# A change to a kernel

A Trainium2 kernel in raw Bass for eight cores. Each change is traced through the code before it is run; then its result is given, and at the end why.

## The inputs

From the reference program:

~~~python
kernel_name = 'mk_seq_preln_d1_jaxref_1024_941ef7'
def setup_inputs(seed: int = 0):
    np.random.seed(seed)
    _w = jnp.asarray
    def _L0_attn_setup():
        import jax, jax.numpy as jnp
        import numpy as np
        INF_APPROX = 1e+30
        ROTARY_BASE = 10000.0
        D_HEAD = 128
        def _rope(x, base=ROTARY_BASE):
            _, length, _, width = x.shape
            half = width // 2
            positions = jnp.arange(length, dtype=x.dtype)
            dims = jnp.arange(half, dtype=x.dtype)
            ang_freqs = jnp.power(base, -dims / half)
            radians = positions[:, None] * ang_freqs[None, :]
            cos = jnp.cos(radians)[None, :, None, :]
            sin = jnp.sin(radians)[None, :, None, :]
            even, odd = jnp.split(x, 2, axis=-1)
            return jnp.concatenate([even * cos - odd * sin, even * sin + odd * cos], axis=-1)
        key = jax.random.key(seed)
        k1, k2, k3, k4, k5 = jax.random.split(key, 5)
        B, T, M, H, D = (2, 4096, 1024, 8, 128)
        n_layer = 24
        x = jax.random.normal(k1, (B, T, M), dtype=jnp.float32)
        std_qkv = M ** (-0.5)
        std_o = (M * 2 * n_layer) ** (-0.5)
        w_aq = jnp.zeros((M, H, D), dtype=jnp.float32)
        w_ak = std_qkv * jax.random.normal(k3, (M, H, D), dtype=jnp.float32)
        w_av = std_qkv * jax.random.normal(k4, (M, H, D), dtype=jnp.float32)
        w_ao = std_o * jax.random.normal(k5, (H, D, M), dtype=jnp.float32)
        return {'x': x, 'w_aq': w_aq, 'w_ak': w_ak, 'w_av': w_av, 'w_ao': w_ao}
    _L0_attn_in = _L0_attn_setup()
    def _L0_ffn_setup():
        import jax, jax.numpy as jnp
        import numpy as np
        D, H, E, K, S = (1024, 2048, 8, 2, 1)
        B, L = (4, 2048)
        key = jax.random.key(seed)
        ks = jax.random.split(key, 9)
        std = 0.02
        return {'x': jax.random.normal(ks[0], (B, L, D), dtype=jnp.float32), 'router_w': jax.random.normal(ks[1], (E, D), dtype=jnp.float32) * std, 'experts_bias': jnp.zeros((E,), dtype=jnp.float32), 'w1': jax.random.normal(ks[2], (E, D, H), dtype=jnp.float32) * std, 'w3': jax.random.normal(ks[3], (E, D, H), dtype=jnp.float32) * std, 'w2': jax.random.normal(ks[4], (E, H, D), dtype=jnp.float32) * std, 'sw1': jax.random.normal(ks[5], (S, D, H), dtype=jnp.float32) * std, 'sw3': jax.random.normal(ks[6], (S, D, H), dtype=jnp.float32) * std, 'sw2': jax.random.normal(ks[7], (S, H, D), dtype=jnp.float32) * std}
    _L0_ffn_in = _L0_ffn_setup()
    _d = {
        "L0_attn_x": _L0_attn_in["x"],
        "L0_attn_w_aq": _L0_attn_in["w_aq"],
        "L0_attn_w_ak": _L0_attn_in["w_ak"],
        "L0_attn_w_av": _L0_attn_in["w_av"],
        "L0_attn_w_ao": _L0_attn_in["w_ao"],
        "L0_ffn_router_w": _L0_ffn_in["router_w"],
        "L0_ffn_experts_bias": _L0_ffn_in["experts_bias"],
        "L0_ffn_w1": _L0_ffn_in["w1"],
        "L0_ffn_w3": _L0_ffn_in["w3"],
        "L0_ffn_w2": _L0_ffn_in["w2"],
        "L0_ffn_sw1": _L0_ffn_in["sw1"],
        "L0_ffn_sw3": _L0_ffn_in["sw3"],
        "L0_ffn_sw2": _L0_ffn_in["sw2"],
    }
    _x0 = _d["L0_attn_x"]
    _d["L0_attn_x"] = jax.random.normal(jax.random.fold_in(jax.random.key(seed), 1), (8, 2048, 1024), dtype=_x0.dtype)
    del _x0
    return _d
~~~

## The kernel

This version passes the check below. Parts that the changes do not touch are left out, as marked.

~~~python
import numpy as np
import ml_dtypes
import concourse.bass as bass
import concourse.mybir as mybir
from concourse.bass_utils import run_bass_kernel_spmd
from contextlib import ExitStack
F32 = mybir.dt.float32
BF16 = mybir.dt.bfloat16
I32 = mybir.dt.int32
AF = mybir.ActivationFunctionType
ALU = mybir.AluOpType
AX = mybir.AxisListType
T = 2048
DM = 1024
NH = 8
DH = 128
NE = 8
HF = 2048
KC = DM // 128
NTT = T // 128
NB = 39
NSH = NTT
NBLK = NSH + NB
NEG = -1e30
EPS = 1e-5
VP = 130
XR = 10
SKIP = 8192
def host_consts():
# ... lines 30 to 34 left out
    sn = np.concatenate([np.sin(rad), np.sin(rad)], 0)
    csn = np.concatenate([cs, sn], 1).astype(np.float32)
    r = np.arange(128)
    ident = np.eye(128)
    tri = np.where(r[:, None] > r[None, :], NEG, 0.0)
    rot = np.zeros((128, 128))
    rot[r[:64], r[:64] + 64] = -1.0
    rot[r[:64] + 64, r[:64]] = 1.0
    before = np.where(r[:, None] < r[None, :], 1.0, 0.0)
    cb = np.concatenate([ident, tri, rot.T, before, np.ones((128, 128))], 1).astype(ml_dtypes.bfloat16)
    row = np.concatenate([8.0 - np.arange(8), 128.0 * np.arange(16), np.arange(NB)])
    cf = np.concatenate([np.tile(row, (128, 1)), np.arange(2)[None, :] * 128 + r[:, None],
                         np.arange(8)[None, :] * 128 + r[:, None], np.full((128, 1), -0.5),
                         np.full((128, 1), 0.5)], 1).astype(np.float32)
    ci = (np.arange(NTT)[None, :] * 128 + r[:, None]).astype(np.int32)
    tb0 = np.zeros((NB * 128, 2), dtype=np.int32)
    tb0[:, 0] = T + np.tile(r, NB)
    return {"c_csn": csn, "c_b": np.ascontiguousarray(cb), "c_f": np.ascontiguousarray(cf),
            "c_i": np.ascontiguousarray(ci), "c_tb": tb0,
            "c_zf": np.zeros((128, DM), dtype=np.float32),
            "c_zb": np.zeros((128, DM), dtype=ml_dtypes.bfloat16)}
NCF = 8 + 16 + NB + 2 + 8 + 2
def build_nc():
    nc = bass.Bass("TRN2", target_bir_lowering=False)
    def inp(name, shape, dt):
        return nc.dram_tensor(name, shape, dt, kind="ExternalInput").ap()
    x_d = inp("x", [T, DM], F32)
    wq_d = inp("wq", [128, 8192], F32)
    wk_d = inp("wk", [128, 8192], F32)
    wv_d = inp("wv", [128, 8192], F32)
    wo_d = inp("wo", [128, 8192], F32)
    rw_d = inp("rw", [128, 64], F32)
    eb_d = inp("eb", [NE], F32)
    w13_d = inp("w13", [(NE + 1) * 2 * 128, 16384], F32)
    w2_d = inp("w2", [(NE + 1) * 8 * 128, 2048], F32)
    csn_d = inp("c_csn", [128, 2 * T], F32)
    cb_d = inp("c_b", [128, 640], BF16)
    cf_d = inp("c_f", [128, NCF], F32)
    ci_d = inp("c_i", [128, NTT], I32)
    tb0_d = inp("c_tb", [NB * 128, 2], I32)
    zf_d = inp("c_zf", [128, DM], F32)
    zb_d = inp("c_zb", [128, DM], BF16)
    out_d = nc.dram_tensor("out", [T + 128, DM], F32, kind="ExternalOutput").ap()
    w13b_d = nc.dram_tensor("w13b", [(NE - 1) * 2 * 128, 16384], BF16).ap()
    xn2_d = nc.dram_tensor("xn2", [T + 128, DM], BF16).ap()
    tb_d = nc.dram_tensor("tb", [NB * 128, 2], I32).ap()
    def sb(name, n, dt=BF16):
        return nc.alloc_sbuf_tensor(name, [128, n], dt)
    w13 = sb("w13s", 32768)
    w2v = sb("w2v", NTT * NH * VP)
    ot = sb("ot", 8 * T)
    wvo = sb("wvo", 8192)
    al = sb("al", 21504)
    xr_t = sb("xr", 3 * DM, F32)
    xn_t = sb("xn", 2 * DM)
    cb = sb("cb", 640)
    cf = sb("cf", NCF, F32)
    rwT = sb("rwT", 64)
    bias_rep = sb("bias_rep", 8, F32)
    stat = sb("stat", 4 * 12, F32)
    mv = sb("mv", 4 * 2, F32)
    lnp = sb("lnp", 4 * 3, F32)
    mxs = sb("mxs", 8, F32)
    negm = sb("negm", 2, F32)
    rl = sb("rl", 8, F32)
    lg = sb("lg", 128, F32)
    ci = sb("ci", NTT, I32)
    wvo_f = wvo[:, :].bitcast(F32)
    wvo_i = wvo[:, :].bitcast(I32)
    r_c, r_oh1, r_oh2 = (wvo_f[:, i * 128:(i + 1) * 128] for i in range(3))
    r_m = wvo_f[:, 384:480]
    r_e = wvo_f[:, 480:512]
    r_b = wvo_f[:, 512:512 + NB * 3]
    r_sel = wvo[:, 1280:1408]
    slot_i = wvo_i[:, 704:736]
    pk = wvo_i[:, 736:800]
    idx13 = wvo_i[:, 800:800 + NB * 2]
    idx2 = wvo_i[:, 960:960 + NB * 8]
    tbl = wvo_i[:, 1280:1280 + NB * 2]
    identb, trimask, rotm = cb[:, 0:128], cb[:, 128:256], cb[:, 256:384]
    beforem, onesm = cb[:, 384:512], cb[:, 512:640]
    w8 = cf[:, 0:8]
    thr = cf[:, 8:24]
    iob = cf[:, 24:24 + NB]
    pcol13 = cf[:, 24 + NB:26 + NB]
    pcol2 = cf[:, 26 + NB:34 + NB]
    mhalf = cf[:, 34 + NB:35 + NB]
    phalf = cf[:, 35 + NB:36 + NB]
    wq_s = w13[:, 0:8192]
    wk_s = w13[:, 8192:16384]
    xnT = w13[:, 16384:32768]
    va = w2v[:, :].rearrange("p (t h c) -> p t h c", t=NTT, h=NH)
    w2_s = w2v[:, 0:16384]
    def qk_s(h, which):
        o = (h % 2) * 4096 + which * 2048
        return al[:, o:o + 2048]
    cs_s = al[:, 8192:10240]
    sn_s = al[:, 10240:12288]
    pt = [al[:, 12288 + i * 512:12288 + (i + 1) * 512] for i in range(4)]
    qb = [al[:, 14336 + i * 512:14336 + (i + 1) * 512] for i in range(2)]
    sq = [al[:, 15360 + i * 512:15360 + (i + 1) * 512] for i in range(2)]
    obf = [al[:, 16384 + i * 512:16384 + (i + 1) * 512] for i in range(2)]
    alf = al[:, :].bitcast(F32)
    t1a = [alf[:, 8704 + i * 512:8704 + (i + 1) * 512] for i in range(2)]
    t1b = [alf[:, 9728 + i * 512:9728 + (i + 1) * 512] for i in range(2)]
    xn2T = [al[:, i * 1024:(i + 1) * 1024] for i in range(XR)]
    eo = [al[:, 10240 + i * 512:10240 + (i + 1) * 512] for i in range(4)]
    eoT = [al[:, 12288 + i * 2048:12288 + (i + 1) * 2048] for i in range(2)]
    slu = [al[:, 16384 + i * 512:16384 + (i + 1) * 512] for i in range(2)]
    yt = [alf[:, 8704 + i * 1024:8704 + (i + 1) * 1024] for i in range(2)]
    xr = [xr_t[:, i * DM:(i + 1) * DM] for i in range(3)]
    xn = [xn_t[:, i * DM:(i + 1) * DM] for i in range(2)]
    otf = ot[:, :].bitcast(F32)
    xl = [otf[:, i * DM:(i + 1) * DM] for i in range(8)]
    def xs_of(g):
        return xl[g % 8] if g < NTT else xr[g % 3]
    xrb = xr_t[:, :].bitcast(BF16)
    xgT = [xrb[:, i * 1024:(i + 1) * 1024] for i in range(2)]
    yt3 = yt + [xr[2]]
    def yt_of(n):
        return yt[n % 2] if n < NSH else yt3[(n - NSH) % 3]
    def yt_free(n):
        return n - 1 if n < NSH + 2 else n - 2
    ps = [nc.alloc_psum_tensor(f"ps{i}", [128, 512], F32).ap() for i in range(8)]
    psb = [p[:, :].bitcast(BF16) for p in ps]
    stack = ExitStack()
    nc._ch_stack = stack
    def sem(name):
        return stack.enter_context(nc.semaphore(name))
    ld_c = sem("ld_c")
    ld_ci = sem("ld_ci")
    ld_xl = [sem(f"ld_xl{i}") for i in range(8)]
    ld_w = [sem(f"ld_w{i}") for i in range(3)]
    ld_wo = sem("ld_wo")
    ld_tab = sem("ld_tab")
    ld_x = [sem(f"ld_x{i}") for i in range(3)]
    init_d = sem("init_d")
    st_x2 = [sem(f"st_x2{i}") for i in range(3)]
    st_xn = [sem(f"st_xn{i}") for i in range(2)]
    precast = sem("precast")
    ls13 = [sem(f"ls13_{i}") for i in range(4)]
    ls2 = [sem(f"ls2_{i}") for i in range(8)]
    l13 = [sem(f"l13_{i}") for i in range(2)]
    st_w = [sem(f"st_w{i}") for i in range(2)]
    cp_w = sem("cp_w")
    l2 = [sem(f"l2_{i}") for i in range(8)]
    ld_xg = [sem(f"ld_xg{i}") for i in range(2)]
    acc_y = sem("acc_y")
    sc_tb = sem("sc_tb")
    ld_tb = sem("ld_tb")
    vone = sem("vone")
    ln_st = sem("ln_st")
    ln_ag = sem("ln_ag")
    ln_pl = sem("ln_pl")
    xn_act = sem("xn_act")
    ln_tp = sem("ln_tp")
    ln_te = sem("ln_te")
    v_pe = sem("v_pe")
    v_evd = sem("v_evd")
    v_eva = sem("v_eva")
    pj_pe = sem("pj_pe")
    rp_qb = sem("rp_qb")
    rp_rot = sem("rp_rot")
    rp_cos = sem("rp_cos")
    rp_sin = sem("rp_sin")
    rp_out = sem("rp_out")
    sq_pl = sem("sq_pl")
    nm_pe = sem("nm_pe")
    mx_dve = sem("mx_dve")
    ng_pl = sem("ng_pl")
    sc_pe = sem("sc_pe")
    ex_act = sem("ex_act")
    pv_pe = sem("pv_pe")
    rl_dve = sem("rl_dve")
    o_ev = sem("o_ev")
    ot_pe = sem("ot_pe")
    ot_ev = sem("ot_ev")
    wo_pe = sem("wo_pe")
    x2_dve = sem("x2_dve")
    lg_pe = sem("lg_pe")
    lg_ev = sem("lg_ev")
    rt = sem("rt")
    rt_act = sem("rt_act")
    rt_pe = sem("rt_pe")
    a_pe = sem("a_pe")
    si_act = sem("si_act")
    eo_dve = sem("eo_dve")
    tp_pe = sem("tp_pe")
    te_dve = sem("te_dve")
    w2f_pe = sem("w2f_pe")
    y_act = sem("y_act")
    y_dve = sem("y_dve")
    xt_pe = sem("xt_pe")
    xt_act = sem("xt_act")
    RT_SEL = 15
    RT_SLOT = 37
    RT_IDX = 54
    def steps(h):
        s = 0
        for qc in range(4):
            for kt in range(4 * qc + 4):
                yield s, qc, kt
                s += 1
    QSTART = (0, 4, 12, 24)
    def sp_prog(e):
        e.dma_start(out=cb[:, :], in_=cb_d).then_inc(ld_c, 16)
        e.dma_start(out=cf[:, :], in_=cf_d).then_inc(ld_c, 16)
        for tt in range(NTT):
            if tt >= 8:
                e.wait_ge(xn_act, tt - 7)
            e.dma_start(out=xl[tt % 8], in_=x_d[tt * 128:(tt + 1) * 128, :]).then_inc(ld_xl[tt % 8], 16)
        e.dma_start(out=ci[:, :], in_=ci_d).then_inc(ld_ci, 16)
        e.dma_start(out=bias_rep[:, :],
                    in_=eb_d.rearrange("(a b) -> a b", a=1).broadcast_to([128, 8])).then_inc(ld_ci, 16)
        for g in range(NTT, NTT + 3):
            e.dma_start(out=xr[g % 3], in_=x_d[(g - 16) * 128:(g - 15) * 128, :]).then_inc(ld_x[g % 3], 16)
        e.dma_start(out=tb_d, in_=tb0_d).then_inc(init_d, 16)
        e.dma_start(out=xn2_d[T:T + 128, :], in_=zb_d).then_inc(init_d, 16)
        e.dma_start(out=out_d[T:T + 128, :], in_=zf_d).then_inc(init_d, 16)
        for tt in range(NTT):
            g = NTT + tt
            e.wait_ge(x2_dve, 2 * tt + 2)
            e.dma_start(out=out_d[tt * 128:(tt + 1) * 128, :], in_=xr[g % 3]).then_inc(st_x2[g % 3], 16)
            e.wait_ge(xn_act, g + 1)
            e.dma_start(out=xn2_d[tt * 128:(tt + 1) * 128, :], in_=xn[tt % 2]).then_inc(st_xn[tt % 2], 16)
            if tt + 3 < NTT:
                e.wait_ge(st_x2[g % 3], 16 * (tt // 3 + 1))
                e.dma_start(out=xr[g % 3], in_=x_d[(tt + 3) * 128:(tt + 4) * 128, :]).then_inc(ld_x[g % 3], 16)
        e.wait_ge(sc_tb, 16 * 32)
        e.dma_start(out=tbl[:, :].rearrange("p (b c) -> p b c", c=2),
                    in_=tb_d.rearrange("(b p) c -> p b c", p=128)).then_inc(ld_tb, 16)
        for i in range(3):
            e.wait_ge(st_x2[i], 16 * len(range((i - 16) % 3, 16, 3)))
        e.wait_ge(init_d, 48)
        e.wait_ge(acc_y, 16 * NBLK)
    def pool_ln(e, g):
        p = lnp[:, (g % 4) * 3:(g % 4) * 3 + 3]
        m = mv[:, (g % 4) * 2:(g % 4) * 2 + 2]
        e.wait_ge(ln_ag, g + 1)
        if g >= 4:
            e.wait_ge(xn_act, g - 3)
        e.tensor_scalar_add(p[:, 0:1], m[:, 1:2], EPS).then_inc(ln_pl, 1)
        e.wait_ge(ln_pl, 3 * g + 1)
        e.tensor_tensor(p[:, 1:2], p[:, 0:1], mhalf, ALU.pow).then_inc(ln_pl, 1)
        e.wait_ge(ln_pl, 3 * g + 2)
        e.tensor_scalar(p[:, 2:3], m[:, 0:1], p[:, 1:2], -1.0, ALU.mult, ALU.mult).then_inc(ln_pl, 1)
    def pool_rope(e, r):
        h, which, ts = r // 8, (r % 8) // 4, r % 4
        dst = qk_s(h, which)[:, ts * 512:(ts + 1) * 512]
        e.wait_ge(rp_cos, r + 1)
        e.wait_ge(rp_sin, r + 1)
        e.tensor_add(dst, t1a[r % 2], t1b[r % 2]).then_inc(rp_out, 1)
        e.wait_ge(rp_out, r + 1)
        if r >= 2:
            e.wait_ge(nm_pe, r - 1)
        e.tensor_mul(sq[r % 2], dst, dst).then_inc(sq_pl, 1)
    def pool_bound(e, h):
        nm = negm[:, h % 2:h % 2 + 1]
        e.wait_ge(mx_dve, 2 * h + 2)
        if h >= 2:
            e.wait_ge(ex_act, 40 * (h - 1))
        e.tensor_mul(mxs[:, 2:3], mxs[:, 0:1], mxs[:, 1:2]).then_inc(ng_pl, 1)
        e.wait_ge(ng_pl, 4 * h + 1)
        e.tensor_scalar_add(mxs[:, 3:4], mxs[:, 2:3], 1e-30).then_inc(ng_pl, 1)
        e.wait_ge(ng_pl, 4 * h + 2)
        e.tensor_tensor(mxs[:, 4:5], mxs[:, 3:4], phalf, ALU.pow).then_inc(ng_pl, 1)
        e.wait_ge(ng_pl, 4 * h + 3)
        e.tensor_scalar_mul(nm, mxs[:, 4:5], -1.02 / DH).then_inc(ng_pl, 1)
    def pool_precast(e, i):
        e.dma_start(out=w13b_d[(i - 4) * 64:(i - 3) * 64, :], in_=w13_d[i * 64:(i + 1) * 64, :],
                    max_dma_last_dim=8192).then_inc(precast, 16)
    def pool_acc(e, lim, n):
        e.wait_ge(y_act, n + 1)
        e.wait_ge(y_dve, n + 1)
        if n > 0:
            e.wait_ge(acc_y, 16 * n)
        if n < NSH:
            g = NTT + n
            e.wait_ge(st_x2[g % 3], 16 * (n // 3 + 1))
            e.dma_start(out=out_d[n * 128:(n + 1) * 128, :], in_=yt_of(n),
                        accum_op=ALU.add).then_inc(acc_y, 16)
        else:
            b = n - NSH
            if b == 0:
                e.wait_ge(init_d, 48)
            e.indirect_dma_start(out=out_d, out_offset=bass.IndirectOffsetOnAxis(ap=tbl[:, 2 * b:2 * b + 1], axis=0),
                                 in_=yt_of(n), in_offset=None, bounds_check=lim, oob_is_err=True,
                                 compute_op=ALU.add).then_inc(acc_y, 16)
    def pool_g13(e, lim, b, k):
        if b < NE:
            e.wait_ge(precast, 16 * 4 * b)
        e.wait_ge(a_pe, 4 * (NSH + b - 1) + 2 * k + 2)
        e.indirect_dma_start(out=w13[:, k * 16384:(k + 1) * 16384], out_offset=None, in_=w13b_d[0:256 * min(b, NE - 1), :],
                             in_offset=bass.IndirectOffsetOnAxis(ap=idx13[:, 2 * b + k:2 * b + k + 1], axis=0),
                             bounds_check=lim, oob_is_err=False).then_inc(l13[k], 16)
    def pool_stage(e, c):
        e.wait_ge(wo_pe, 32)
        e.dma_start(out=ot[:, c * 8192:(c + 1) * 8192], in_=w13_d[0:128, c * 8192:(c + 1) * 8192],
                    max_dma_last_dim=8192).then_inc(st_w[c], 16)
    def pool_w2first(e, j):
        e.wait_ge(w2f_pe, 8 * (NSH - 1) + j + 1)
        e.dma_start(out=w2_s[:, j * 2048:(j + 1) * 2048],
                    in_=w2_d[j * 128:(j + 1) * 128, :]).then_inc(l2[j], 16)
    def pool_g2(e, lim, b, j):
        e.wait_ge(w2f_pe, 8 * (NSH + b - 1) + j + 1)
        e.indirect_dma_start(out=w2_s[:, j * 2048:(j + 1) * 2048], out_offset=None, in_=w2_d[0:NE * 1024, :],
                             in_offset=bass.IndirectOffsetOnAxis(ap=idx2[:, 8 * b + j:8 * b + j + 1], axis=0),
                             bounds_check=lim, oob_is_err=False).then_inc(l2[j], 16)
    def pool_xg(e, lim, b):
        if b >= 2:
            e.wait_ge(xt_pe, b - 1)
        e.indirect_dma_start(out=xn[b % 2], out_offset=None, in_=xn2_d,
                             in_offset=bass.IndirectOffsetOnAxis(ap=tbl[:, 2 * b:2 * b + 1], axis=0),
                             bounds_check=lim, oob_is_err=True).then_inc(ld_xg[b % 2], 16)
    def pool_prog(e):
        limt = e.to_reg(T + 127)
        lims = e.to_reg(NB * 128 - 1)
        lim13s = [e.to_reg(256 * x - 1) for x in range(1, NE)]
        lim2 = e.to_reg(NE * 1024 - 1)
        e.dma_start(out=wvo[:, :], in_=wv_d, max_dma_last_dim=8192).then_inc(ld_w[0], 16)
        e.dma_start(out=wq_s, in_=wq_d, max_dma_last_dim=8192).then_inc(ld_w[1], 16)
        e.dma_start(out=wk_s, in_=wk_d, max_dma_last_dim=8192).then_inc(ld_w[2], 16)
        e.dma_start(out=al[:, 8192:12288], in_=csn_d, max_dma_last_dim=8192).then_inc(ld_tab, 16)
        e.dma_start(out=rwT[:, :], in_=rw_d).then_inc(ld_tab, 16)
        e.memset(va[:, :, :, 128:129], 1.0).then_inc(vone, 1)
        e.wait_ge(ld_c, 32)
        npc = 4
        for g in range(NTT):
            pool_ln(e, g)
            if g in (7, 11, 15):
                pool_precast(e, npc)
                npc += 1
        for r in range(64):
            pool_rope(e, r)
            if r % 8 == 7:
                pool_bound(e, r // 8)
            if r % 5 == 4:
                pool_precast(e, npc)
                npc += 1
            if r == 7:
                e.wait_ge(v_pe, 32)
                e.dma_start(out=wvo[:, :], in_=wo_d, max_dma_last_dim=8192).then_inc(ld_wo, 16)
        e.wait_ge(pj_pe, 64)
        for c in range(4):
            i = NE * 2 + c // 2
            e.dma_start(out=w13[:, c * 8192:(c + 1) * 8192],
                        in_=w13_d[i * 128:(i + 1) * 128, (c % 2) * 8192:(c % 2 + 1) * 8192],
                        max_dma_last_dim=8192).then_inc(ls13[c], 16)
        e.wait_ge(pv_pe, 320)
        for j in range(8):
            i = NE * 8 + j
            e.dma_start(out=w2_s[:, j * 2048:(j + 1) * 2048],
                        in_=w2_d[i * 128:(i + 1) * 128, :]).then_inc(ls2[j], 16)
        pool_ln(e, 16)
        pool_ln(e, 17)
        for n in range(NSH):
            if 2 * n + 2 < NTT:
                pool_ln(e, 16 + 2 * n + 2)
            if n >= 1:
                pool_acc(e, limt, n - 1)
            if 2 * n + 3 < NTT:
                pool_ln(e, 16 + 2 * n + 3)
            if npc < NE * 4 - 4:
                pool_precast(e, npc)
                npc += 1
            if n == 10:
                e.wait_ge(init_d, 48)
                e.wait_ge(rt, RT_SLOT)
            if 10 <= n < 14:
                for i in range(8 * (n - 10), 8 * (n - 9)):
                    e.indirect_dma_start(
                        out=tb_d, out_offset=bass.IndirectOffsetOnAxis(ap=slot_i[:, i:i + 1], axis=0),
                        in_=pk[:, 2 * i:2 * i + 2], in_offset=None,
                        bounds_check=lims, oob_is_err=True).then_inc(sc_tb, 16)
            if n == 14:
                e.wait_ge(ld_tb, 16)
                e.wait_ge(st_xn[0], 128)
                e.wait_ge(st_xn[1], 128)
                e.wait_ge(ln_tp, 32)
                pool_xg(e, limt, 0)
                pool_xg(e, limt, 1)
            if n in (9, 11):
                pool_stage(e, (n - 9) // 2)
            if n == NSH - 1:
                for c in (2, 3):
                    e.wait_ge(a_pe, 4 * n + c + 1)
                    e.dma_start(out=w13[:, c * 8192:(c + 1) * 8192],
                                in_=w13_d[128:256, (c % 2) * 8192:(c % 2 + 1) * 8192],
                                max_dma_last_dim=8192).then_inc(l13[1], 16)
        for n in range(NSH, NBLK):
            b = n - NSH
            e.wait_ge(a_pe, 4 * n + 1)
            if b > 1:
                pool_g2(e, lim2, b - 1, 6)
                pool_g2(e, lim2, b - 1, 7)
            if b == 0:
                for j in range(8):
                    pool_w2first(e, j)
                e.wait_ge(rt, RT_IDX)
            if b + 1 < NB:
                pool_g13(e, lim13s[min(b, NE - 2)], b + 1, 0)
            if b > 0:
                for j in range(3):
                    pool_g2(e, lim2, b, j)
            pool_acc(e, limt, n - 1)
            e.wait_ge(a_pe, 4 * n + 3)
            if b + 2 < NB:
                pool_xg(e, limt, b + 2)
            if b > 0:
                for j in range(3, 6):
                    pool_g2(e, lim2, b, j)
            if b + 1 < NB:
                pool_g13(e, lim13s[min(b, NE - 2)], b + 1, 1)
            if 1 <= b <= 3:
                for i in range((1, 2, 1)[b - 1]):
                    pool_precast(e, npc)
                    npc += 1
        pool_g2(e, lim2, NB - 1, 6)
        pool_g2(e, lim2, NB - 1, 7)
        pool_acc(e, limt, NBLK - 1)
    def pe_proj(e, r, k0, k1):
        h, which, ts = r // 8, (r % 8) // 4, r % 4
        w = wq_s if which == 0 else wk_s
        if k0 == 0:
            if r >= 2:
                e.wait_ge(rp_cos, r - 1)
                e.wait_ge(rp_qb, r - 1)
            else:
                e.wait_ge(v_evd, 16)
                e.wait_ge(v_eva, 16)
                e.wait_ge(ln_te, 16)
            e.wait_ge(ld_w[1 + which], 16)
        for kc in range(k0, k1):
            mm = e.matmul(ps[r % 2], w[:, kc * 1024 + h * 128:kc * 1024 + (h + 1) * 128],
                          xnT[:, kc * T + ts * 512:kc * T + ts * 512 + 512], start=kc == 0, stop=kc == KC - 1)
            if kc == KC - 1:
                mm.then_inc(pj_pe, 1)
    def pe_rot(e, r, n_ot):
        e.wait_ge(rp_qb, r + 1)
        if r > 0:
            e.wait_ge(rp_sin, r)
        if n_ot > 0:
            e.wait_ge(ot_ev, n_ot)
        e.matmul(ps[2], rotm, qb[r % 2], start=True, stop=True).then_inc(rp_rot, 1)
    def pe_nrm(e, r):
        e.wait_ge(sq_pl, r + 1)
        if r % 4 == 0 and r > 0:
            e.wait_ge(mx_dve, r // 4)
        e.matmul(ps[3], onesm, sq[r % 2], start=r % 4 == 0, stop=r % 4 == 3).then_inc(nm_pe, 1)
    def pe_score(e, h, s, qc, kt):
        k = 40 * h + s
        if s == 0:
            e.wait_ge(rp_out, 8 * h + 8)
        if k >= 2:
            e.wait_ge(ex_act, k - 1)
        c0 = 128 * max(kt - 4 * qc, 0)
        diag = kt >= 4 * qc
        sbk = ps[4 + k % 2]
        mm = e.matmul(sbk[:, c0:512], qk_s(h, 1)[:, kt * 128:(kt + 1) * 128],
                      qk_s(h, 0)[:, qc * 512 + c0:(qc + 1) * 512], start=True, stop=True)
        if diag:
# ... lines 496 to 510 left out
    def pe_ot(e, i, n_rot):
        e.wait_ge(o_ev, 2 * i + 2)
        e.wait_ge(rp_sin, n_rot)
        if i > 0:
            e.wait_ge(ot_ev, i)
        for q in range(4):
            mm = e.transpose(psb[2][:, q * 128:(q + 1) * 128], obf[i % 2][:, q * 128:(q + 1) * 128], identb)
        mm.then_inc(ot_pe, 1)
    def pe_wo(e, tt, n_c):
        if tt > 0:
            e.wait_ge(x2_dve, 2 * tt)
        if n_c > 0:
            e.wait_ge(y_act, n_c)
            e.wait_ge(y_dve, n_c)
        for hf in range(2):
            for h in range(NH):
                mm = e.matmul(ps[6 + hf], ot[:, h * T + tt * 128:h * T + (tt + 1) * 128],
                              wvo[:, h * 1024 + hf * 512:h * 1024 + (hf + 1) * 512], start=h == 0, stop=h == NH - 1)
            mm.then_inc(wo_pe, 1)
    def pe_lnt(e, g, bank):
        e.wait_ge(xn_act, g + 1)
        for kc in range(KC):
            mm = e.transpose(psb[bank][:, kc * 128:(kc + 1) * 128], xn[g % 2][:, kc * 128:(kc + 1) * 128], identb)
        mm.then_inc(ln_tp, 1)
    def pe_lt(e, tt):
        if tt > 0:
            e.wait_ge(ln_te, 16 + tt)
            e.wait_ge(lg_ev, tt)
        pe_lnt(e, 16 + tt, 3)
    def pe_lg(e, tt):
        e.wait_ge(ln_te, 16 + tt + 1)
        for kc in range(KC):
            mm = e.matmul(ps[3][:, 0:8], xn2T[tt % XR][:, kc * 128:(kc + 1) * 128], rwT[:, kc * 8:(kc + 1) * 8],
                          start=kc == 0, stop=kc == KC - 1)
        mm.then_inc(lg_pe, 1)
    def pe_a(e, n, c):
        cc = 4 * n + c
        if cc >= 2:
            e.wait_ge(si_act, cc - 1)
            e.wait_ge(eo_dve, cc - 1)
        if n < NSH:
            e.wait_ge(ls13[c], 16)
            e.wait_ge(ln_te, 16 + n + 1)
            xs = xn2T[n % XR]
        else:
            b = n - NSH
            if c >= 2:
                e.wait_ge(l13[1], 16 * (b + 2))
            elif b > 0:
                e.wait_ge(l13[0], 16 * b)
            else:
                e.wait_ge(cp_w, 4 * c + 4)
            e.wait_ge(xt_act, b + 1)
            xs = xgT[b % 2]
        for kc in range(KC):
            w = c * 8192 + kc * 1024
            e.matmul(ps[cc % 2], xs[:, kc * 128:(kc + 1) * 128], w13[:, w:w + 512], start=kc == 0, stop=kc == KC - 1)
            mm = e.matmul(ps[4 + cc % 2], xs[:, kc * 128:(kc + 1) * 128], w13[:, w + 512:w + 1024],
                          start=kc == 0, stop=kc == KC - 1)
        mm.then_inc(a_pe, 1)
    def pe_t(e, n, c):
        cc = 4 * n + c
        e.wait_ge(eo_dve, cc + 1)
        if cc > 0:
            e.wait_ge(te_dve, cc)
        for q in range(4):
            mm = e.transpose(psb[2][:, q * 128:(q + 1) * 128], eo[cc % 4][:, q * 128:(q + 1) * 128], identb)
        mm.then_inc(tp_pe, 1)
    def pe_c(e, n, n_wo):
        e.wait_ge(te_dve, 4 * n + 4)
        e.wait_ge(x2_dve, 2 * n_wo)
        if n > 0:
            e.wait_ge(y_act, n)
            e.wait_ge(y_dve, n)
        for hc in range(16):
            if hc % 2 == 0:
                if n < NSH:
                    e.wait_ge(ls2[hc // 2], 16)
                else:
                    e.wait_ge(l2[hc // 2], 16 * (n - NSH + 1))
            for hf in range(2):
                w = hc * 1024 + hf * 512
                mm = e.matmul(ps[6 + hf], eoT[n % 2][:, hc * 128:(hc + 1) * 128], w2_s[:, w:w + 512],
                              start=hc == 0, stop=hc == 15)
            if hc % 2 == 1:
                mm.then_inc(w2f_pe, 1)
    def pe_xt(e, b):
        e.wait_ge(ld_xg[b % 2], 16 * (b // 2 + 1))
        if b > 0:
            e.wait_ge(xt_act, b)
        for kc in range(KC):
            mm = e.transpose(psb[3][:, kc * 128:(kc + 1) * 128], xn[b % 2][:, kc * 128:(kc + 1) * 128], identb)
        mm.then_inc(xt_pe, 1)
    def pe_rank(e):
        sel3 = r_sel[:, :].rearrange("p (t x) -> p t x", x=8)
        e.wait_ge(rt, RT_SEL)
        e.matmul(ps[3][:, 0:128], beforem, r_sel[:, :], start=True, stop=False, skip_group_check=True)
        for tt in range(NTT - 1):
            m = NTT - 1 - tt
            e.matmul(ps[3][:, (tt + 1) * 8:128], onesm, sel3[:, tt:tt + 1, :].broadcast_to([128, m, 8]),
                     start=False, stop=False, skip_group_check=True)
        for tt in range(NTT):
            mm = e.matmul(ps[3][:, 128:136], onesm, r_sel[:, tt * 8:(tt + 1) * 8], start=False,
                          stop=tt == NTT - 1, skip_group_check=True)
        mm.then_inc(rt_pe, 1)
    def pe_prog(e):
        e.wait_ge(ld_c, 32)
        for tt in range(NTT + 1):
            if tt < NTT:
                if tt >= 2:
                    e.wait_ge(ln_te, tt - 1)
                pe_lnt(e, tt, 2 + tt % 2)
            if tt > 0:
                v = tt - 1
                e.wait_ge(ln_te, v + 1)
                e.wait_ge(ld_w[0], 16)
                if v >= 2:
                    e.wait_ge(v_evd, v - 1)
                    e.wait_ge(v_eva, v - 1)
                for hf in range(2):
                    for kc in range(KC):
                        mm = e.matmul(ps[4 * (v % 2) + hf], xnT[:, kc * T + v * 128:kc * T + (v + 1) * 128],
                                      wvo[:, kc * 1024 + hf * 512:kc * 1024 + (hf + 1) * 512],
                                      start=kc == 0, stop=kc == KC - 1)
# ... lines 635 to 678 left out
        for n in range(NBLK):
# ... lines 680 to 692 left out
            pe_t(e, n, 0)
            if NSH - 1 <= n < NBLK - 1:
                pe_xt(e, n + 1 - NSH)
            if n == 9:
                pe_rank(e)
# ... lines 698 to 710 left out
    def dve_stats(e, g):
        st = stat[:, (g % 4) * 12:(g % 4) * 12 + 12]
        if g < NTT:
            e.wait_ge(ld_xl[g % 8], 16 * (g // 8 + 1))
        else:
            e.wait_ge(x2_dve, 2 * (g - NTT) + 2)
        if g >= 4:
            e.wait_ge(ln_pl, 3 * (g - 3))
        e.bn_stats(st[:, 0:6], xs_of(g)[:, 0:512]).then_inc(ln_st, 1)
        e.bn_stats(st[:, 6:12], xs_of(g)[:, 512:1024]).then_inc(ln_st, 1)
        e.wait_ge(ln_st, 2 * g + 2)
        e.bn_aggr(mv[:, (g % 4) * 2:(g % 4) * 2 + 2], st).then_inc(ln_ag, 1)
    def dve_cos(e, r):
        e.wait_ge(rp_qb, r + 1)
        if r == 0:
            e.wait_ge(ld_tab, 32)
        if r >= 2:
            e.wait_ge(rp_out, r - 1)
        ts = r % 4
        e.tensor_mul(t1a[r % 2], ps[r % 2], cs_s[:, ts * 512:(ts + 1) * 512]).then_inc(rp_cos, 1)
    def dve_sin(e, r):
        ts = r % 4
        e.wait_ge(rp_rot, r + 1)
        if r >= 2:
            e.wait_ge(rp_out, r - 1)
        e.tensor_mul(t1b[r % 2], ps[2], sn_s[:, ts * 512:(ts + 1) * 512]).then_inc(rp_sin, 1)
    def dve_mx(e, r):
        q = r // 4
        e.wait_ge(nm_pe, r + 1)
        if q >= 2:
            e.wait_ge(ng_pl, 4 * (q // 2))
        e.reduce_max(mxs[:, q % 2:q % 2 + 1], ps[3], axis=AX.X).then_inc(mx_dve, 1)
    def dve_oev(e, i):
        h, qc = i // 4, i % 4
        e.wait_ge(pv_pe, 40 * h + QSTART[qc] + 4 * qc + 4)
        if i >= 2:
            e.wait_ge(ot_pe, i - 1)
        for k in range(2):
            o3 = ps[6 + k].rearrange("p (a c) -> p a c", a=2)
            r2 = rl[:, (i % 2) * 4 + 2 * k:(i % 2) * 4 + 2 * k + 2].rearrange("p (a c) -> p a c", c=1)
            e.reciprocal(r2, o3[:, :, 128:129]).then_inc(rl_dve, 1)
            e.wait_ge(rl_dve, 2 * i + k + 1)
            e.tensor_mul(obf[i % 2][:, k * 256:(k + 1) * 256].rearrange("p (a c) -> p a c", a=2), o3[:, :, 0:128],
                         r2.broadcast_to([128, 2, 128])).then_inc(o_ev, 1)
    def dve_otev(e, i):
        h, qc = i // 4, i % 4
        e.wait_ge(ot_pe, i + 1)
        e.tensor_copy(ot[:, h * T + qc * 512:h * T + (qc + 1) * 512], psb[2][:, 0:512]).then_inc(ot_ev, 1)
    def dve_x2(e, tt):
        g = NTT + tt
        e.wait_ge(ld_x[g % 3], 16 * (tt // 3 + 1))
        for hf in range(2):
            e.wait_ge(wo_pe, 2 * tt + hf + 1)
            xs = xr[g % 3][:, hf * 512:(hf + 1) * 512]
            e.tensor_add(xs, xs, ps[6 + hf]).then_inc(x2_dve, 1)
        dve_stats(e, g)
    def dve_lg(e, tt):
        e.wait_ge(lg_pe, tt + 1)
        e.tensor_add(lg[:, tt * 8:(tt + 1) * 8], ps[3][:, 0:8], bias_rep[:, :]).then_inc(lg_ev, 1)
    def dve_mul(e, n, c):
        cc = 4 * n + c
        e.wait_ge(a_pe, cc + 1)
        e.wait_ge(si_act, cc + 1)
        if cc >= 4:
            e.wait_ge(tp_pe, cc - 3)
        e.tensor_mul(eo[cc % 4], ps[4 + cc % 2], slu[cc % 2]).then_inc(eo_dve, 1)
    def dve_tev(e, n, c):
        cc = 4 * n + c
        e.wait_ge(tp_pe, cc + 1)
        if n >= 2:
            e.wait_ge(w2f_pe, 8 * (n - 1))
        e.tensor_copy(eoT[n % 2][:, c * 512:(c + 1) * 512], psb[2][:, 0:512]).then_inc(te_dve, 1)
    def dve_y(e, n):
        e.wait_ge(w2f_pe, 8 * n + 8)
        if n >= 2:
            e.wait_ge(acc_y, 16 * yt_free(n))
        if n < NSH:
            e.tensor_copy(yt_of(n)[:, 512:1024], ps[7]).then_inc(y_dve, 1)
        else:
            b = n - NSH
            e.wait_ge(ld_tb, 16)
            e.tensor_scalar_mul(yt_of(n)[:, 512:1024], ps[7],
                                tbl[:, 2 * b + 1:2 * b + 2].bitcast(F32)).then_inc(y_dve, 1)
    def r3(t, a=0):
        return t[:, a:a + 128].rearrange("p (t x) -> p t x", x=8)
    def rm(i):
        return r_m[:, i * 16:(i + 1) * 16]
    def bc8(t):
        return t.rearrange("p (t o) -> p t o", o=1).broadcast_to([128, 16, 8])
    def bce(t):
        return t.rearrange("p (o x) -> p o x", o=1).broadcast_to([128, 16, 8])
    def dve_route_top(e, rnd, k):
        src = lg if rnd == 0 else r_oh2
        if rnd == 0:
            e.wait_ge(lg_ev, 16)
        else:
            e.wait_ge(rt, k)
        e.tensor_reduce(rm(rnd), r3(src), AX.X, ALU.max).then_inc(rt, 1)
        e.wait_ge(rt, k + 1)
        e.tensor_tensor(r3(r_c), r3(src), bc8(rm(rnd)), ALU.is_equal).then_inc(rt, 1)
        e.wait_ge(rt, k + 2)
        e.tensor_tensor(r3(r_c), r3(r_c), bce(w8), ALU.mult).then_inc(rt, 1)
    def dve_route_hot(e, rnd, k):
        oh = r_oh1 if rnd == 0 else r_oh2
        e.wait_ge(rt, k + 3)
        e.tensor_reduce(rm(2), r3(r_c), AX.X, ALU.max).then_inc(rt, 1)
# ... lines 817 to 821 left out
        if rnd == 0:
            e.scalar_tensor_tensor(r_oh2[:, :], r_oh1[:, :], NEG, lg[:, :], ALU.mult, ALU.add).then_inc(rt, 1)
        else:
            e.tensor_sub(rm(3), rm(0), rm(1)).then_inc(rt, 1)
            e.tensor_add(r_sel[:, :], r_oh1[:, :], r_oh2[:, :]).then_inc(rt, 1)
# ... lines 827 to 847 left out
    def dve_route_cum(e):
        k = RT_SEL + 8
        for sh, src, dst in ((1, nb, ca), (2, ca, cb8), (4, cb8, ca)):
            e.wait_ge(rt, k)
            e.tensor_copy(dst[:, 0:sh], src[:, 0:sh]).then_inc(rt, 1)
            e.tensor_add(dst[:, sh:8], src[:, sh:8], src[:, 0:8 - sh]).then_inc(rt, 1)
            k += 2
# ... lines 855 to 871 left out
    def dve_route_blk(e):
        k = RT_SLOT
        e.tensor_scalar(ea, iob, ca[:, 0:1], None, ALU.is_ge).then_inc(rt, 1)
        k += 1
        for x in range(1, 8):
            src, dst = (ea, eb2) if x % 2 else (eb2, ea)
            e.wait_ge(rt, k)
            e.scalar_tensor_tensor(dst, iob, ca[:, x:x + 1], src, ALU.is_ge, ALU.add).then_inc(rt, 1)
            k += 1
        e.wait_ge(rt, k)
        e.tensor_scalar_min(ea, eb2, 7.0).then_inc(rt, 1)
# ... lines 883 to 899 left out
    def dve_unstage(e, c, q0):
        e.wait_ge(a_pe, 4 * (NSH - 1) + c + 1)
        e.wait_ge(st_w[c], 16)
        for q in range(q0, q0 + 2):
            o = c * 8192 + q * 2048
            e.tensor_copy(w13[:, o:o + 2048], ot[:, o:o + 2048]).then_inc(cp_w, 1)
    def dve_prog(e):
        for tt in range(3):
# ... lines 908 to 923 left out
        for h in range(NH):
            for s, qc, kt in steps(h):
                if kt == 4 * qc + 3:
                    dve_oev(e, 4 * h + qc)
                if h + 1 < NH:
# ... lines 929 to 933 left out
                    if s in (21, 33):
                        dve_mx(e, r0 + (3 if s == 21 else 7))
                if (s == 2 and h > 0) or s in (7, 16, 28):
                    dve_otev(e, n_ot)
# ... lines 938 to 944 left out
        for n in range(NBLK):
# ... lines 946 to 954 left out
            if n == 10:
                dve_route_slot(e)
            if n == NSH - 1:
                dve_unstage(e, 0, 0)
            dve_mul(e, n, 1)
            if n > 0:
                dve_y(e, n - 1)
            dve_tev(e, n, 0)
            if n == NSH - 1:
                dve_unstage(e, 0, 2)
            if n == 8:
# ... lines 966 to 969 left out
            dve_tev(e, n, 1)
            if n == NSH - 1:
                dve_unstage(e, 1, 0)
            if 2 * n + 3 < NTT:
# ... lines 974 to 983 left out
            dve_tev(e, n, 2)
            if n == NSH - 1:
                dve_unstage(e, 1, 2)
            if n == 8:
# ... lines 988 to 992 left out
    def act_apply(e, g):
        p = lnp[:, (g % 4) * 3:(g % 4) * 3 + 3]
        e.wait_ge(ln_pl, 3 * g + 3)
        if g >= 2:
            e.wait_ge(ln_tp, g - 1)
        if g >= NTT + 2:
            e.wait_ge(st_xn[g % 2], 16 * ((g - NTT) // 2))
        e.activation(xn[g % 2], xs_of(g), AF.Identity, bias=p[:, 2:3], scale=p[:, 1:2]).then_inc(xn_act, 1)
    def act_lte(e, tt):
        e.wait_ge(ln_tp, 16 + tt + 1)
        if tt >= XR:
            e.wait_ge(a_pe, 4 * (tt - XR) + 4)
        e.activation(xn2T[tt % XR], psb[3], AF.Copy).then_inc(ln_te, 1)
    def act_qb(e, r):
        e.wait_ge(pj_pe, r + 1)
        if r >= 2:
            e.wait_ge(rp_rot, r - 1)
        e.activation(qb[r % 2], ps[r % 2], AF.Copy).then_inc(rp_qb, 1)
    def act_exp(e, h, s, qc, kt):
        k = 40 * h + s
        c0 = 128 * max(kt - 4 * qc, 0)
        if s == 0:
            e.wait_ge(ng_pl, 4 * h + 4)
        e.wait_ge(sc_pe, k + 1)
        if k >= 4:
            e.wait_ge(pv_pe, k - 3)
        e.activation(pt[k % 4][:, c0:512], ps[4 + k % 2][:, c0:512], AF.Exp, bias=negm[:, h % 2:h % 2 + 1],
                     scale=1.0 / DH).then_inc(ex_act, 1)
    def act_silu(e, n, c):
        cc = 4 * n + c
        e.wait_ge(a_pe, cc + 1)
        if cc >= 2:
            e.wait_ge(eo_dve, cc - 1)
        e.activation(slu[cc % 2], ps[cc % 2], AF.Silu).then_inc(si_act, 1)
    def act_y(e, n):
        e.wait_ge(w2f_pe, 8 * n + 8)
        if n >= 2:
            e.wait_ge(acc_y, 16 * yt_free(n))
        if n < NSH:
            e.activation(yt_of(n)[:, 0:512], ps[6], AF.Copy).then_inc(y_act, 1)
        else:
            b = n - NSH
            e.wait_ge(ld_tb, 16)
            e.activation(yt_of(n)[:, 0:512], ps[6], AF.Copy,
                         scale=tbl[:, 2 * b + 1:2 * b + 2].bitcast(F32)).then_inc(y_act, 1)
    def act_prog(e):
# ... lines 1039 to 1062 left out
        for n in range(NBLK):
# ... lines 1064 to 1069 left out
            if n > 0:
                act_y(e, n - 1)
            if NSH - 1 <= n < NBLK - 1:
                b = n + 1 - NSH
                e.wait_ge(xt_pe, b + 1)
                e.activation(xgT[b % 2], psb[3], AF.Copy).then_inc(xt_act, 1)
# ... lines 1076 to 1095 left out
def kernel(L0_attn_x, L0_attn_w_aq, L0_attn_w_ak, L0_attn_w_av, L0_attn_w_ao,
# ... lines 1097 to 1101 left out
    def f32(a):
        return np.asarray(a, dtype=np.float32)
    def rows(w, n):
        return np.ascontiguousarray(f32(w).reshape(n, 128, -1).transpose(1, 0, 2).reshape(128, -1))
# ... lines 1106 to 1111 left out
    eb = np.ascontiguousarray(f32(L0_ffn_experts_bias))
    w1 = np.concatenate([f32(L0_ffn_w1), f32(L0_ffn_sw1)], axis=0).reshape(NE + 1, 8, 128, 4, 512)
    w3 = np.concatenate([f32(L0_ffn_w3), f32(L0_ffn_sw3)], axis=0).reshape(NE + 1, 8, 128, 4, 512)
    w13 = np.stack([w1, w3], axis=4).transpose(0, 3, 2, 1, 4, 5).reshape(NE + 1, 2, 2, 128, 8192)
    w13 = np.ascontiguousarray(w13.transpose(0, 1, 3, 2, 4)).reshape(-1, 16384)
    w2 = np.concatenate([f32(L0_ffn_w2), f32(L0_ffn_sw2)], axis=0).reshape(NE + 1, 8, 2, 128, 1024)
    w2 = np.ascontiguousarray(w2.transpose(0, 1, 3, 2, 4)).reshape(-1, 2048)
    if _nc_cache is None:
        _nc_cache = build_nc()
    nc = _nc_cache
    shared = {"wq": wq, "wk": wk, "wv": wv, "wo": wo, "rw": rw, "eb": eb, "w13": w13, "w2": w2, **_consts}
    in_maps = [dict(shared, x=np.ascontiguousarray(x[bi])) for bi in range(8)]
    res = run_bass_kernel_spmd(nc, in_maps, core_ids=list(range(8)))
    return np.stack([np.asarray(r["out"], dtype=np.float32)[:T] for r in res.results], axis=0)
~~~

## The check

Each version is built for the chip and then run in the instruction-level simulator with its race detector on. The run must end, and the outputs must be finite and agree with the reference within bounds. A version can fail by a data race, a semaphore race, a deadlock, NaN or inf, wrong values, a read of memory that it has not written, or a refusal by the build. The simulator fills memory that was never written with NaN and refuses most reads of bytes that still belong to an earlier tile.

## Change 1, to the kernel above

~~~diff
--- before.py
+++ after.py
@@ -76,6 +76,8 @@
     zb_d = inp("c_zb", [128, DM], BF16)
     out_d = nc.dram_tensor("out", [T + 128, DM], F32, kind="ExternalOutput").ap()
     w13b_d = nc.dram_tensor("w13b", [(NE - 1) * 2 * 128, 16384], BF16).ap()
+    w13z_d = nc.dram_tensor("w13z", [128, 16384], BF16).ap()
+    w2z_d = nc.dram_tensor("w2z", [512, 2048], BF16).ap()
     xn2_d = nc.dram_tensor("xn2", [T + 128, DM], BF16).ap()
     tb_d = nc.dram_tensor("tb", [NB * 128, 2], I32).ap()
     def sb(name, n, dt=BF16):
@@ -172,6 +174,10 @@
     st_x2 = [sem(f"st_x2{i}") for i in range(3)]
     st_xn = [sem(f"st_xn{i}") for i in range(2)]
     precast = sem("precast")
+    cast_z13 = sem("cast_z13")
+    cast_z2 = sem("cast_z2")
+    lz13 = sem("lz13")
+    lz2 = [sem(f"lz2_{i}") for i in range(4)]
     ls13 = [sem(f"ls13_{i}") for i in range(4)]
     ls2 = [sem(f"ls2_{i}") for i in range(8)]
     l13 = [sem(f"l13_{i}") for i in range(2)]
@@ -263,6 +269,16 @@
         e.wait_ge(sc_tb, 16 * 32)
         e.dma_start(out=tbl[:, :].rearrange("p (b c) -> p b c", c=2),
                     in_=tb_d.rearrange("(b p) c -> p b c", p=128)).then_inc(ld_tb, 16)
+        e.wait_ge(cast_z13, 32)
+        for c in (2, 3):
+            e.wait_ge(a_pe, 4 * (NSH - 1) + c + 1)
+            e.dma_start(out=w13[:, c * 8192:(c + 1) * 8192],
+                        in_=w13z_d[:, (c % 2) * 8192:(c % 2 + 1) * 8192]).then_inc(lz13, 16)
+        e.wait_ge(cast_z2, 16)
+        for j in range(4, 8):
+            e.wait_ge(w2f_pe, 8 * (NSH - 1) + j + 1)
+            e.dma_start(out=w2_s[:, j * 2048:(j + 1) * 2048],
+                        in_=w2z_d[(j - 4) * 128:(j - 3) * 128, :]).then_inc(lz2[j - 4], 16)
         for i in range(3):
             e.wait_ge(st_x2[i], 16 * len(range((i - 16) % 3, 16, 3)))
         e.wait_ge(init_d, 48)
@@ -303,6 +319,15 @@
     def pool_precast(e, i):
         e.dma_start(out=w13b_d[(i - 4) * 64:(i - 3) * 64, :], in_=w13_d[i * 64:(i + 1) * 64, :],
                     max_dma_last_dim=8192).then_inc(precast, 16)
+    def pool_precast7(e, q):
+        r = (NE - 2) * 256 + q * 16
+        e.dma_start(out=w13b_d[r:r + 16, :], in_=w13_d[r + 256:r + 272, :],
+                    max_dma_last_dim=8192).then_inc(precast, 16)
+    def pool_cast_z13(e, i):
+        e.dma_start(out=w13z_d[i * 64:(i + 1) * 64, :], in_=w13_d[128 + i * 64:128 + (i + 1) * 64, :],
+                    max_dma_last_dim=8192).then_inc(cast_z13, 16)
+    def pool_cast_z2(e):
+        e.dma_start(out=w2z_d[:, :], in_=w2_d[512:1024, :]).then_inc(cast_z2, 16)
     def pool_acc(e, lim, n):
         e.wait_ge(y_act, n + 1)
         e.wait_ge(y_dve, n + 1)
@@ -322,7 +347,7 @@
                                  compute_op=ALU.add).then_inc(acc_y, 16)
     def pool_g13(e, lim, b, k):
         if b < NE:
-            e.wait_ge(precast, 16 * 4 * b)
+            e.wait_ge(precast, 16 * (4 * b if b < 7 else 40))
         e.wait_ge(a_pe, 4 * (NSH + b - 1) + 2 * k + 2)
         e.indirect_dma_start(out=w13[:, k * 16384:(k + 1) * 16384], out_offset=None, in_=w13b_d[0:256 * min(b, NE - 1), :],
                              in_offset=bass.IndirectOffsetOnAxis(ap=idx13[:, 2 * b + k:2 * b + k + 1], axis=0),
@@ -413,14 +438,12 @@
                 e.wait_ge(ln_tp, 32)
                 pool_xg(e, limt, 0)
                 pool_xg(e, limt, 1)
+            if n in (3, 5):
+                pool_cast_z13(e, (n - 3) // 2)
+            if n == 7:
+                pool_cast_z2(e)
             if n in (9, 11):
                 pool_stage(e, (n - 9) // 2)
-            if n == NSH - 1:
-                for c in (2, 3):
-                    e.wait_ge(a_pe, 4 * n + c + 1)
-                    e.dma_start(out=w13[:, c * 8192:(c + 1) * 8192],
-                                in_=w13_d[128:256, (c % 2) * 8192:(c % 2 + 1) * 8192],
-                                max_dma_last_dim=8192).then_inc(l13[1], 16)
         for n in range(NSH, NBLK):
             b = n - NSH
             e.wait_ge(a_pe, 4 * n + 1)
@@ -428,7 +451,7 @@
                 pool_g2(e, lim2, b - 1, 6)
                 pool_g2(e, lim2, b - 1, 7)
             if b == 0:
-                for j in range(8):
+                for j in range(4):
                     pool_w2first(e, j)
                 e.wait_ge(rt, RT_IDX)
             if b + 1 < NB:
@@ -436,6 +459,8 @@
             if b > 0:
                 for j in range(3):
                     pool_g2(e, lim2, b, j)
+            if 1 <= b <= 5:
+                pool_precast7(e, 3 * b - 3)
             pool_acc(e, limt, n - 1)
             e.wait_ge(a_pe, 4 * n + 3)
             if b + 2 < NB:
@@ -443,12 +468,14 @@
             if b > 0:
                 for j in range(3, 6):
                     pool_g2(e, lim2, b, j)
+            if 1 <= b <= 5:
+                pool_precast7(e, 3 * b - 2)
             if b + 1 < NB:
                 pool_g13(e, lim13s[min(b, NE - 2)], b + 1, 1)
-            if 1 <= b <= 3:
-                for i in range((1, 2, 1)[b - 1]):
-                    pool_precast(e, npc)
-                    npc += 1
+            if 1 <= b <= 5:
+                pool_precast7(e, 3 * b - 1)
+            if b == 5:
+                pool_precast7(e, 15)
         pool_g2(e, lim2, NB - 1, 6)
         pool_g2(e, lim2, NB - 1, 7)
         pool_acc(e, limt, NBLK - 1)
@@ -555,7 +582,10 @@
         else:
             b = n - NSH
             if c >= 2:
-                e.wait_ge(l13[1], 16 * (b + 2))
+                if b > 0:
+                    e.wait_ge(l13[1], 16 * b)
+                else:
+                    e.wait_ge(lz13, 32)
             elif b > 0:
                 e.wait_ge(l13[0], 16 * b)
             else:
@@ -586,8 +616,12 @@
             if hc % 2 == 0:
                 if n < NSH:
                     e.wait_ge(ls2[hc // 2], 16)
+                elif hc < 8:
+                    e.wait_ge(l2[hc // 2], 16 * (n - NSH + 1))
+                elif n > NSH:
+                    e.wait_ge(l2[hc // 2], 16 * (n - NSH))
                 else:
-                    e.wait_ge(l2[hc // 2], 16 * (n - NSH + 1))
+                    e.wait_ge(lz2[hc // 2 - 4], 16)
             for hf in range(2):
                 w = hc * 1024 + hf * 512
                 mm = e.matmul(ps[6 + hf], eoT[n % 2][:, hc * 128:(hc + 1) * 128], w2_s[:, w:w + 512],
~~~

### Trace

1. Hunks in order.
 - New DRAM tensors `w13z_d` [128,16384] and `w2z_d` [512,2048], both BF16.
 - New semaphores `cast_z13`, `cast_z2`, `lz13` and four `lz2`.
 - `sp_prog`: after the `tbl` load, two loads into `w13` slices c=2,3 and four into `w2_s` slices j=4..7.
 - New Pool helpers: `pool_precast7` (16-row casts into `w13b_d`), `pool_cast_z13`, `pool_cast_z2`.
 - `pool_g13`: for b=7 the `precast` wait becomes 16*40.
 - Pool loop n<16: casts at n=3,5,7 added; direct c=2,3 loads at n=15 removed.
 - Pool block loop: `pool_w2first` for j<4 only; sixteen `pool_precast7` calls replace four `pool_precast` calls.
 - `pe_a`: c>=2 waits `lz13` for block 0 and `l13[1]` at 16*b afterwards.
 - `pe_c`: j>=4 waits `lz2` for block 0 and `l2[j]` at 16*b afterwards.

2. Contents of `w13z_d`. `pool_cast_z13(e, i)` copies `w13_d[128 + i*64:128 + (i+1)*64, :]` to rows i*64 and up. The call `(n - 3) // 2` gives i=0 at n=3 and i=1 at n=5. Rows 0..127 therefore hold w13 rows 128..255, the range the removed load took directly. SP reads columns `(c % 2) * 8192`, so c=2 takes 0..8191 and c=3 takes 8192..16383, as before. Does SP read before the cast lands? `e.wait_ge(cast_z13, 32)` needs the full 16 from both of the only two DMAs on that semaphore.

3. Contents of `w2z_d`. The cast takes `w2_d[512:1024, :]`, which is expert 0's j=4..7 at 128 rows each. SP's `w2z_d[(j - 4) * 128:(j - 3) * 128, :]` gives j=4 rows 0..127 and j=7 rows 384..511. `cast_z2` has one DMA and the wait is 16, so all four slices have a writer that finishes first.

4. Legality. The Trainium skill's page "DMA: Bandwidth & Descriptors" ties a cast during DMA to GpSimd. The SP transfers have 128 rows of 16 KiB or 4 KiB, far below 65,535 descriptors per engine. No SBUF or PSUM allocation grows, and seven semaphores are added to roughly 110 against the 256 on the core, of which some are reserved.

5. Overwrite of `w13` by SP. c=2 waits `a_pe` 4*15+3 = 63, so A(15,2), the last shared-expert reader of that slice, has completed; c=3 waits 64. A(15,c) itself waited `ls13[c]`, so the earlier DMA into the slice has landed. DVE's `dve_unstage` writes only columns 0..16383, so it is disjoint.

6. Counts on `l13[1]`. Formerly two direct loads put in 32, and block b waited 16*(b+2). Now only `pool_g13(.., b, 1)` increments it, once per b from 1. Block 1 waits 16, block 20 waits 320, block 38 waits 608, and the gathers issued for it number exactly b. Block 0 waits `lz13` 32, which is the total of its two increments.
 Can gather 1 overtake SP's load? It waits `a_pe` 4*16+2+2 = 68, which is A(16,3), and PE waited `lz13` before that. The write pair is ordered through PE.

7. Overwrite of `w2_s` and its counts. SP waits `w2f_pe` 8*15+j+1: 125 for j=4, 128 for j=7, the moment C(15) has finished that slice. In `pe_c`, hc=0..6 selects j=0..3, where Pool's first load plus b gathers gives 16*(b+1). For hc=8..14, block 0 waits `lz2[hc // 2 - 4]`, indices 0..3. Block 1 waits `l2[j]` 16, meeting the single `pool_g2(1, j)`; block 38 waits 608, with 38 gathers, the last of j=6,7 issued after the loop. `pool_g2(1, 4)` waits `w2f_pe` 133, which C(16) increments only after its `lz2[0]` wait. So SP's write, PE's read and Pool's gather follow each other.

8. Expert 7 casts. `r = 1536 + q * 16`. For b=1..5 the calls are q=3b-3, 3b-2, 3b-1: b=1 gives 0,1,2; b=3 gives 6,7,8; b=5 gives 12,13,14, then 15. Rows 1536..1791 are each covered once, from w13 rows 1792..2047, matching the passing offset of 256.
 Earlier precasts: 3 in the LN loop, 12 in the rope loop, then `npc` 19..27 in n=0..8, total 24, covering rows 0..1535. Sum with the new sixteen: 40, so 16*40 = 640 is reachable and means all of them. `pool_g13(7, ..)` is called at b=6, after the last issue at b=5, so Pool does not wait on a DMA it has yet to issue.

9. Could a wait on `precast` be met by the wrong increments? For gather 6 at b=5 the wait is 384 while small expert-7 casts may be in flight. A 16-row transfer has slowest dimension 16. The Trainium skill's DMA page warns that two DMAs in flight sharing one semaphore can satisfy a count early, with each engine's increment landing only after every earlier write of that engine. In the kernel shown, the same shape already exists: gather 2 waits 128 with 24 casts issued on Pool, and gather 6 waits 384 with all 28 issued. The new casts stay on that one issuing engine and semaphore, so no new incrementer appears; what grows is the number of trailing casts. As a memory matter, gathers up to 6 read at most `w13b_d[0:1536]`, disjoint from rows 1536 and up, and the 24 earlier casts were issued before the block loop began, at least seven shared-tile trips earlier. This stays a small residual doubt and not a finding.

10. Deadlock. SP's new waits come after the `tbl` load, so `ld_tb` for Pool n=14 is already issued. SP then needs `cast_z13` (Pool n=3,5), `a_pe` 63 and 64, `cast_z2` (Pool n=7), and `w2f_pe` 125..128. A(15,*) and C(15) use `ls13` and `ls2`, none of it fed by these SP loads. SP orders the w13 loads ahead of the w2 ones, so if PE reaches A(16,2) before C(15), `lz13` does not depend on C(15). The interleaving of PE calls is partly left out; either order closes. `acc_y`, awaited at SP's end, depends on no later SP work.

11. Waits lost with the removed Pool code. Pool no longer holds `a_pe` 63/64 at n=15, but its next trip opens with `a_pe` 4*16+1 = 65, which is stronger. It no longer holds `w2f_pe` 125..128 at b=0; the following gathers carry `a_pe` 66 and 68, and `pool_acc(15)` carries `y_act` and `y_dve` 16. Nothing found rests on the dropped waits.

12. Weighing. Row ranges, counts and the two changed hand-overs agree. The riskiest new access is SP's write into `w2_s` j=4..7, next to Pool's gathers into the same slices; `e.wait_ge(lz2[hc // 2 - 4], 16)` in PE, ahead of the `w2f_pe` increments Pool waits on, closes it. The remaining doubt is the shared `precast` count of step 9. The forecast is a pass.

Verdict before the run: it passes the check (chance of passing: 88 in 100).

### Result

The version passed the check.

## Why change 1 passed

A near version failed with a semaphore race:

~~~text
SemaphoreRace: PE (I-9403) waits for semaphore $128 lz2 >= 16, which can be met by SP (I-179) (incremented it to 16) and also by SP (I-185) (incremented it to 64): on hardware the wait may pass after either.
~~~

From that version to this one:

~~~diff
--- before.py
+++ after.py
@@ -178,5 +178,5 @@
     cast_z2 = sem("cast_z2")
     lz13 = sem("lz13")
-    lz2 = sem("lz2")
+    lz2 = [sem(f"lz2_{i}") for i in range(4)]
     ls13 = [sem(f"ls13_{i}") for i in range(4)]
     ls2 = [sem(f"ls2_{i}") for i in range(8)]
@@ -279,5 +279,5 @@
             e.wait_ge(w2f_pe, 8 * (NSH - 1) + j + 1)
             e.dma_start(out=w2_s[:, j * 2048:(j + 1) * 2048],
-                        in_=w2z_d[(j - 4) * 128:(j - 3) * 128, :]).then_inc(lz2, 16)
+                        in_=w2z_d[(j - 4) * 128:(j - 3) * 128, :]).then_inc(lz2[j - 4], 16)
         for i in range(3):
             e.wait_ge(st_x2[i], 16 * len(range((i - 16) % 3, 16, 3)))
@@ -622,5 +622,5 @@
                     e.wait_ge(l2[hc // 2], 16 * (n - NSH))
                 else:
-                    e.wait_ge(lz2, 16 * (hc // 2 - 3))
+                    e.wait_ge(lz2[hc // 2 - 4], 16)
             for hf in range(2):
                 w = hc * 1024 + hf * 512
~~~

The easiest place to break is block 0's hand-over of `w2_s` slices j=4..7 from SP to PE. SP issues four loads with only `e.wait_ge(w2f_pe, 8 * (NSH - 1) + j + 1)` between them, so no load waits for the previous one to land and all four can be in flight.

The near version put all four on one `lz2`. Its message says PE's wait for 16 "can be met by SP (I-179) (incremented it to 16) and also by SP (I-185) (incremented it to 64)". Those are likely the j=4 and j=7 loads. The Trainium skill gives the chip rule: a DMA's engines finish independently, so with two DMAs in flight on one semaphore a count may be filled by the later one while the earlier slice has not landed.

Here `lz2 = [sem(f"lz2_{i}") for i in range(4)]` gives each load its own semaphore, and `e.wait_ge(lz2[hc // 2 - 4], 16)` needs exactly that load's full increment. `lz13` and `cast_z13` are each shared by two DMAs, but their waits ask for 32, the total, so only both together can meet them. PE's wait also stands before the `w2f_pe` increments that hold Pool's gathers into j=4..7.

The trace in hindsight. The forecast was right. Step 7 decided the `w2_s` hand-over, and step 12 named the right line, but for the write order against Pool's gathers. The trace did not say why four semaphores are needed instead of one; step 9 stated the sharing rule and applied it to `precast` alone.

Step 4 is false in "added to roughly 110": the printed declarations make 99 before the change and 106 after.

Step 9's doubt about `precast` is settled for the simulator, which accepted those waits; the chip is not run. Step 10 met the left-out part of `pe_prog` and said so.

To carry over. When several DMA loads that can be in flight together are consumed one at a time, check that no wait can be met by one load and also by another, for example because each has its own semaphore, or because the wait asks for the total of all of them.
